# Layer 0 table merge: adding the second and third scatter tables into the accumulator by DMA, with smaller staging buffers

A Trainium2 kernel in raw Bass, reviewed for correctness before it was run.

## The reference

~~~python
import numpy as np
import jax
import jax.numpy as jnp
def _softmax(x, axis=-1):
    return jax.nn.softmax(x, axis=axis)
def _gelu(x):
    return jax.nn.gelu(x, approximate=True)
def _silu(x):
    return jax.nn.silu(x)
def _sigmoid(x):
    return jax.nn.sigmoid(x)
def _layernorm(x, axis=-1, eps=1e-05):
    m = jnp.mean(x, axis=axis, keepdims=True)
    v = jnp.var(x, axis=axis, keepdims=True)
    return (x - m) / jnp.sqrt(v + eps)
def _scatter_add(tgt, idx, src, axis=0):
    return tgt.at[idx].add(src)
def _segment_sum(src, seg, n):
    return jax.ops.segment_sum(src, seg, n)
kernel_name = 'mk_gnn_resnorm_d4_gnn_r16_92e58b'
def setup_inputs(seed: int=0):
    np.random.seed(seed)
    _w = jnp.asarray
    def _rec_inputs():
        import jax
        import jax.numpy as jnp
        _gk = jax.random.key(seed)
        x = 0.0002542 + 0.9999 * jax.random.normal(jax.random.fold_in(_gk, 1), (12500, 64), jnp.float32)
        src = jax.random.randint(jax.random.fold_in(_gk, 2), (400000,), 0, 12500, jnp.int32)
        dst = jnp.minimum((12500 * jax.random.uniform(jax.random.fold_in(_gk, 3), (400000,)) ** 2.0).astype(jnp.int32), 199999)
        _o = jnp.argsort(dst, stable=True)
        src = src[_o]
        dst = dst[_o]
        edge_type_2 = jax.random.randint(jax.random.fold_in(_gk, 13), (400000,), 0, 2, jnp.int32)
        edge_weight = jax.random.uniform(jax.random.fold_in(_gk, 14), (400000,), jnp.float32, 0.0, 0.999999)
        edge_weight_n2 = jax.random.uniform(jax.random.fold_in(_gk, 15), (400000,), jnp.float32, 0.0, 0.999999)
        return (x, src, dst, edge_type_2, edge_weight, edge_weight_n2)
    x, src, dst, edge_type_2, edge_weight, edge_weight_n2 = _rec_inputs()
    def _L0_gnn_setup():
        import jax, jax.numpy as jnp
        import numpy as np
        N_ENTITIES = 12500
        N_RELATIONS = 2
        EMBED_DIM = 64
        N_EDGES = 125000
        key = jax.random.key(seed)
        k1, k2, k3, k4, k5, k6, k7, k8 = jax.random.split(key, 8)
        edge_index = jax.random.randint(k1, (2, N_EDGES), 0, N_ENTITIES, dtype=jnp.int32)
        edge_type = jax.random.randint(k2, (N_EDGES,), 0, N_RELATIONS, dtype=jnp.int32)
        entity_emb = jax.random.normal(k3, (N_ENTITIES, EMBED_DIM), dtype=jnp.float32)
        relation_emb = jax.random.normal(k4, (N_RELATIONS, EMBED_DIM), dtype=jnp.float32)
        att_w = jax.random.normal(k5, (2 * EMBED_DIM, 1), dtype=jnp.float32) * 0.08
        att_b = jax.random.normal(k6, (1,), dtype=jnp.float32) * 0.08
        W_w = jax.random.normal(k7, (EMBED_DIM, EMBED_DIM), dtype=jnp.float32) * 0.12
        W_b = jax.random.normal(k8, (EMBED_DIM,), dtype=jnp.float32) * 0.12
        return {'edge_index': edge_index, 'edge_type': edge_type, 'entity_emb': entity_emb, 'relation_emb': relation_emb, 'att_w': att_w, 'att_b': att_b, 'W_w': W_w, 'W_b': W_b}
    _L0_gnn_all = _L0_gnn_setup()
    _L0_gnn_in = {k: v for k, v in _L0_gnn_all.items() if k in ('relation_emb', 'att_w', 'att_b', 'W_w', 'W_b')}
    del _L0_gnn_all
    def _L1_gnn_setup():
        import jax, jax.numpy as jnp
        import numpy as np
        N_NODES = 6250
        N_EDGES = 100000
        IN_FEATS = 64
        OUT_FEATS = 64
        key = jax.random.key(seed)
        k_x, k_src, k_dst, k_w = jax.random.split(key, 4)
        x = jax.random.normal(k_x, (N_NODES, IN_FEATS), dtype=jnp.float32)
        src = jax.random.randint(k_src, (N_EDGES,), 0, N_NODES, dtype=jnp.int64)
        dst = jax.random.randint(k_dst, (N_EDGES,), 0, N_NODES, dtype=jnp.int64)
        bound = 1.0 / np.sqrt(IN_FEATS)
        W = jax.random.uniform(k_w, (OUT_FEATS, IN_FEATS), dtype=jnp.float32, minval=-bound, maxval=bound)
        b = jnp.zeros((OUT_FEATS,), dtype=jnp.float32)
        return {'x': x, 'src': src, 'dst': dst, 'W': W, 'b': b}
    _L1_gnn_all = _L1_gnn_setup()
    _L1_gnn_in = {k: v for k, v in _L1_gnn_all.items() if k in ('W', 'b')}
    del _L1_gnn_all
    def _L2_gnn_setup():
        import jax, jax.numpy as jnp
        import numpy as np
        N_NODES = 3125
        N_EDGES = 100000
        N_FEAT = 64
        key = jax.random.key(seed)
        k1, k2, k3 = jax.random.split(key, 3)
        x = jax.random.normal(k1, (N_NODES, N_FEAT), dtype=jnp.float32)
        edge_index = jax.random.randint(k2, (2, N_EDGES), 0, N_NODES, dtype=jnp.int64)
        edge_weights = jax.random.uniform(k3, (N_EDGES,), dtype=jnp.float32)
        return {'x': x, 'edge_index': edge_index, 'edge_weights': edge_weights}
    _L2_gnn_all = _L2_gnn_setup()
    _L2_gnn_in = {k: v for k, v in _L2_gnn_all.items() if k in ()}
    del _L2_gnn_all
    def _L3_gnn_setup():
        import jax, jax.numpy as jnp
        import numpy as np
        N_NODES = 6250
        N_EDGES = 100000
        D_FEAT = 64
        key = jax.random.key(seed)
        k1, k2, k3, k4 = jax.random.split(key, 4)
        inputs = jax.random.normal(k1, (N_NODES, D_FEAT), dtype=jnp.float32)
        eidx = jax.random.randint(k2, (2, N_EDGES), 0, N_NODES, dtype=jnp.int32)
        enorm = jax.random.uniform(k3, (N_EDGES,), dtype=jnp.float32)
        esgn = jax.random.normal(k4, (N_EDGES,), dtype=jnp.float32)
        return {'inputs': inputs, 'eidx': eidx, 'enorm': enorm, 'esgn': esgn}
    _L3_gnn_all = _L3_gnn_setup()
    _L3_gnn_in = {k: v for k, v in _L3_gnn_all.items() if k in ()}
    del _L3_gnn_all
    return {'x': x, 'src': src, 'dst': dst, 'edge_type_2': edge_type_2, 'edge_weight': edge_weight, 'edge_weight_n2': edge_weight_n2, 'L0_gnn_relation_emb': _L0_gnn_in['relation_emb'], 'L0_gnn_att_w': _L0_gnn_in['att_w'], 'L0_gnn_att_b': _L0_gnn_in['att_b'], 'L0_gnn_W_w': _L0_gnn_in['W_w'], 'L0_gnn_W_b': _L0_gnn_in['W_b'], 'L1_gnn_W': _L1_gnn_in['W'], 'L1_gnn_b': _L1_gnn_in['b']}
def reference(x, src, dst, edge_type_2, edge_weight, edge_weight_n2, L0_gnn_relation_emb, L0_gnn_att_w, L0_gnn_att_b, L0_gnn_W_w, L0_gnn_W_b, L1_gnn_W, L1_gnn_b):
    import jax
    import jax.numpy as jnp
    def _L0_gnn_ref(edge_index, edge_type, entity_emb, relation_emb, att_w, att_b, W_w, W_b):
        import jax, jax.numpy as jnp
        import numpy as np
        N_ENTITIES = 12500
        N_RELATIONS = 2
        EMBED_DIM = 64
        N_EDGES = 125000
        head = entity_emb[edge_index[0]]
        tail = entity_emb[edge_index[1]]
        rel = relation_emb[edge_type]
        head_rel = jnp.concatenate([head, rel], axis=-1)
        att_scores = jax.nn.sigmoid(head_rel @ att_w + att_b)
        neighbor_emb = att_scores * tail
        aggr_emb = jax.ops.segment_sum(neighbor_emb, edge_index[0], num_segments=N_ENTITIES)
        return jnp.tanh(aggr_emb @ W_w.T + W_b)
    def _L1_gnn_ref(x, src, dst, W, b):
        import jax, jax.numpy as jnp
        import numpy as np
        N_NODES = 6250
        N_EDGES = 100000
        IN_FEATS = 64
        OUT_FEATS = 64
        n = x.shape[0]
        agg = jax.ops.segment_sum(x[src], dst, num_segments=n)
        deg = jax.ops.segment_sum(jnp.ones(src.shape, x.dtype), dst, num_segments=n)
        h = jnp.where(deg[:, None] > 0, agg, x)
        return h @ W.T + b
    def _L2_gnn_ref(x, edge_index, edge_weights):
        import jax, jax.numpy as jnp
        import numpy as np
        N_NODES = 3125
        N_EDGES = 100000
        N_FEAT = 64
        src = edge_index[0]
        tgt = edge_index[1]
        messages = x[src] * edge_weights[:, None]
        out = jax.ops.segment_sum(messages, tgt, num_segments=x.shape[0])
        return out
    def _L3_gnn_ref(inputs, eidx, enorm, esgn):
        import jax, jax.numpy as jnp
        import numpy as np
        N_NODES = 6250
        N_EDGES = 100000
        D_FEAT = 64
        sidx, tidx = (eidx[0], eidx[1])
        message = inputs[sidx] * (esgn * enorm)[:, None]
        res = jax.ops.segment_sum(message, tidx, num_segments=inputs.shape[0])
        return res
    edge_index = jnp.stack([src, dst])
    x = _layernorm(x + _L0_gnn_ref(edge_index, edge_type_2, x, L0_gnn_relation_emb, L0_gnn_att_w, L0_gnn_att_b, L0_gnn_W_w, L0_gnn_W_b), axis=-1)
    x = _layernorm(x + _L1_gnn_ref(x, src, dst, L1_gnn_W, L1_gnn_b), axis=-1)
    x = _layernorm(x + _L2_gnn_ref(x, edge_index, edge_weight), axis=-1)
    x = _layernorm(x + _L3_gnn_ref(x, edge_index, edge_weight, edge_weight_n2), axis=-1)
    return x
_drawn_inputs = setup_inputs
def setup_inputs(seed=0):
    import zlib
    import numpy as np
    out = dict(_drawn_inputs(seed))
    spreads = {'L1_gnn_b': (0.0, 0.1)}
    factors = {}
    for name, (base, spread) in spreads.items():
        noise = np.random.default_rng([zlib.crc32(name.encode()), seed]).standard_normal(out[name].shape)
        drawn = base * np.exp(spread * noise) if base else spread * noise
        out[name] = jnp.asarray(drawn.astype(out[name].dtype))
    for name, factor in factors.items():
        out[name] = (out[name] * factor).astype(out[name].dtype)
    return out
~~~

## The kernel before

This version passed the check below.

Parts that the change does not touch are left out, as marked.

~~~python
import concourse.bass as bass
from concourse import mybir
from concourse.alu_op_type import AluOpType as ALU
from contextlib import ExitStack
F32, I32, I16, BF16 = mybir.dt.float32, mybir.dt.int32, mybir.dt.int16, mybir.dt.bfloat16
ACT = mybir.ActivationFunctionType
AX = mybir.AxisListType
ds = bass.ds
P = 128
N, F, E = 12500, 64, 400000
C = E // P
GC = 5
NG = C // GC
Q = 125
CQ = C // Q
HQ = CQ // GC
GE = GC * P
T = (N + P - 1) // P
NP = T * P
LAST = N - (T - 1) * P
BT_ = 7
NB = T // BT_
BN = BT_ * P
KEYS = 2 * NP
ROWS = KEYS + P
EPS = 1e-5
NTAB = 3
XW = F + 1
CD = 1350
NT = (C - CD) // GC
G0 = CD // GC
D = 5
DT = D * T
WD = 64
WC = 94
FAR = 65536.0
NOWHERE = 1048576.0
R = 6
OHR = 3
BR = 10
PSD = 4
FZ = 14
# ... lines 43 to 45 left out
MSGS = 2
IDXS = 4
UZ = 5
PARTS = [(0, 200, (5,), 4), (200, 300, (3, 2), 4), (300, 500, (2, 2, 1), 4), (500, 700, (1, 1, 1, 1, 1), 3),
         (700, 1050, (1, 1, 1, 1, 1), 4), (1050, CD, (1, 1, 1, 1, 1), D)]
BLOCKS = [(g + sum(parts[:i]), k) for a, b, parts, _ in PARTS for g in range(a, b, GC) for i, k in enumerate(parts)]
NBLK = len(BLOCKS)
BLOCK_OF = [b for b, (_, k) in enumerate(BLOCKS) for _ in range(k)]
def rows_of(c):
    return next((d for _, b, _, d in PARTS if c < b), WD)
ROWS_OF = [rows_of(c) for c, _ in BLOCKS]
# ... lines 57 to 65 left out
SEGS, SEG_OF = segments(NBLK, WC, 4)
NSEG = len(SEGS) - 1
SEGS0, SEG_OF0 = segments(NB0, WD, 6)
NS0 = len(SEGS0) - 1
def slots(seg_of, block_cost, zone_cost, zones_per, slots_n, first):
    blocks_n, segs_n = len(seg_of), seg_of[-1] + 1
    per = (sum(block_cost) + segs_n * zones_per * zone_cost) / (slots_n - 6 - first)
    blocks, zones = [0], [0]
    b = z = 0
    spent = 0.0
    for n in range(slots_n):
        due = per * (n + 1 - first)
        while spent < due and z < segs_n * zones_per and b and z < zones_per * (seg_of[b - 1] + 1) and \
                (b == blocks_n or seg_of[b] != seg_of[b - 1]) and b == blocks[-1]:
# ... lines 80 to 89 left out
def trailing_slots(block_cost, zone_cost):
    work = []
    for s_ in range(NSEG + 1):
        blocks = list(range(SEGS[s_], SEGS[s_ + 1])) if s_ < NSEG else []
        zones = [(max(len(blocks) // 5, 2) + z * len(blocks) * 7 // (10 * FZ), z) for z in range(FZ if s_ else 0)]
        for i, b in enumerate(blocks):
            work += [(zone_cost, False) for at, _ in zones if at == i] + [(block_cost[b], True)]
        work += [(zone_cost, False) for at, _ in zones if at >= len(blocks)]
    per = sum(cost for cost, _ in work) / (NT - 6)
    blocks, zones = [0], [0]
    i, spent = 0, 0.0
    for n in range(NT):
        b, z = blocks[-1], zones[-1]
        while i < len(work) and spent < per * (n + 1):
            cost, is_block = work[i]
            if not is_block and z % FZ == 0 and zones[-1] < z:
# ... lines 106 to 114 left out
BLOCK_END, ZONE_END = trailing_slots(
    [max(0.17 * k * d, 0.12 * k * d + 0.14 * d + 0.2) for (_, k), d in zip(BLOCKS, ROWS_OF)], 1.5)
QD, QT = 170, 45
NQD, NQT = -(-CD // QD), -(-NT // QT)
def lists_in(per_layer, l, q):
    n = [2, 3, 3]
    return 16 * (sum(n[k] * len(range(q % 2, per_layer, 2)) for k in range(l)) + n[l] * (q // 2 + 1))
NU = -(-T // 4)
BLOCK0_END, ZONE0_END = slots(SEG_OF0, [0.13 * k * d + 0.24 * d for (_, k), d in zip(BLOCKS[:NB0], ROWS_OF)],
                              11.0, NU // UZ, NT0, 8)
def gathered(l, n):
    per_layer = (NT - n % R + R - 1) // R
    return (l * per_layer + n // R + 1) * 16 * GC
def padded(n):
    return -(-n // 8) * 8
ND, ND0, NTT = padded(NBLK), padded(NB0), padded(NT)
NCB = CD - C0
XB_AT = [min(n for n in range(NT0) if BLOCK0_END[n + 1] > SEGS0[s_]) for s_ in range(NS0)]
def landed(n):
    return [16 * (1 + len(range(k, n, NTAB))) for k in range(NTAB)]
def xw_loads(n):
    return 16 * sum(GC if G00 + m < G0 else 1 for m in range(n % 2, n + 1, 2))
SLICES = [(0, 28), (28, 56), (56, 84), (84, T)]
ACC_CLEARS = [(0, 8), (8, 12), (12, NB)]
def acc_cleared(l):
    return NB - 1 + len(ACC_CLEARS) * l
ZONES = [(z * T // FZ, (z + 1) * T // FZ) for z in range(FZ)]
def program(nc, x, src, dst, edge_type_2, edge_weight, edge_weight_n2, rel, att_w, att_b, W0, b0, W1, b1, out):
    ctx = ExitStack()
    with ctx:
        def sb(name, shape, dt=F32):
            return ctx.enter_context(nc.sbuf_tensor(name, shape, dt))
        def sem(name):
            return ctx.enter_context(nc.semaphore(name))
        tables = [nc.dram_tensor(f"table{k}", (ROWS, F), F32, kind="Internal").ap() for k in range(NTAB)]
        xt = [nc.dram_tensor(f"xt{l}", (NP, F), F32, kind="Internal").ap() for l in range(3)]
        key_rows = nc.dram_tensor("key_rows", (NG, GE), I16, kind="Internal").ap()
        cmin_d = nc.dram_tensor("cmin_d", (1, C), I32, kind="Internal").ap()
        base_d = nc.dram_tensor("base_d", (1, C), F32, kind="Internal").ap()
        bad_d = nc.dram_tensor("bad_d", (E,), F32, kind="Internal").ap()
        nbad_d = nc.dram_tensor("nbad_d", (1, 4 * NG), I32, kind="Internal").ap()
        nq_d = nc.dram_tensor("nq_d", (1, Q), F32, kind="Internal").ap()
        src_d, dst_d = (nc.dram_tensor(f"{n}_d", (P, C), F32, kind="Internal").ap() for n in ("src", "dst"))
        deg_d = nc.dram_tensor("deg_d", (1, NP), F32, kind="Internal").ap()
        w_d = nc.dram_tensor("w_d", (2, P, C), F32, kind="Internal").ap()
        AR = 11700
        mem = sb("mem", [P, AR + 2 * CQ * P + 4 * C])
        big = mem[:, AR:AR + 2 * CQ * P + 2 * C]
        src_i, dst_l = (mem[:, AR + 2 * CQ * P + k * C:AR + 2 * CQ * P + (k + 1) * C] for k in (2, 3))
        src_i = src_i.bitcast(I32)
        y = big[:, 0:2 * CQ * P]
        w1_c, w12_c = (big[:, 2 * CQ * P + k * C:2 * CQ * P + (k + 1) * C] for k in range(2))
        dinfo = sb("dinfo", [1, ND + ND0 + NTT + 64 + 32 + padded(NCB)], I16)
        xs = sb("xs", [P, T * XW])
        acc = sb("acc", [P, NP])
        arena = mem[:, 0:AR]
        key_f = arena[:, 0:C]
        same = arena[:, 3125:3765].bitcast(BF16)
# ... lines 173 to 182 left out
        zeros = arena[:, 8455:8455 + ROWS * F // P // 16]
        tsum = arena[:, 2910:2910 + BN]
        zb = [arena[:, at:at + BT_ * F] for at in (4702, 7390)]
        hb = [arena[:, at:at + BT_ * F] for at in (5150, 7838)]
        zT = [arena[0:F + 1, at:at + BN] for at in (3806, 6494)]
        GW = GC * XW
        gbuf = arena[:, 0:R * GW]
        OW = GC * WD
# ... lines 191 to 231 left out
        stat = sb("stat", [P, 3 * T])
        cmin = sb("cmin", [Q, CQ], I32)
        base_q = sb("base_q", [Q, CQ])
        nb_q = sb("nb_q", [Q, HQ])
        nq = sb("nq", [Q, 1])
        nb_i = sb("nb_i", [Q, HQ * 4], I32)
        wlim = sb("wlim", [Q, 1])
        epsc = sb("epsc", [P, 1])
        raw = [acc[0:Q, k * CQ * P:(k + 1) * CQ * P] for k in range(3)] + \
              [y[0:Q, k * CQ * P:(k + 1) * CQ * P] for k in range(2)]
        r_dst, r_src, r_key, r_w, r_w2 = raw
        key16 = acc[0:Q, 3 * CQ * P:3 * CQ * P + CQ * P // 2].bitcast(I16)
        cm_i = w1_c[0:1, :].bitcast(I32)
        cm_f = w12_c[0:1, :]
        brow = w1_c[0:1, :]
        bmin, segb, boff = (arena[0:1, 3125 + k * ND:3125 + k * ND + NBLK] for k in range(3))
        rows0 = 3125 + 3 * ND
        segb0, boff0 = (arena[0:1, rows0 + k * ND0:rows0 + k * ND0 + NB0] for k in range(2))
        gmin = arena[0:1, rows0 + 2 * ND0:rows0 + 2 * ND0 + NT]
        rows1 = rows0 + 2 * ND0 + NTT
        sbase, sbase0 = arena[0:1, rows1:rows1 + NSEG], arena[0:1, rows1 + 64:rows1 + 64 + NS0]
        nq_row = stat[0:1, 0:Q]
        STAGED = AR + 2 * CQ * P + 2 * NTAB * BN
        offs_i, offs0_i, cols_i, bases_i, bases0_i, cbase_i = (
            dinfo[:, sum(m[:k]):sum(m[:k + 1])] for m in [(ND, ND0, NTT, 64, 32, padded(NCB))] for k in range(6))
        si = y[:, 0:CD].bitcast(I32)
        badr = r_src
        kd = dst_l[:, 0:CD]
        nslo = src_i[:, 0:CD].bitcast(F32)
        nkt = key_f[:, 0:C0]
        DENSE_AT = 9730
        dense = [mem[:, DENSE_AT + p * WC * T:DENSE_AT + (p + 1) * WC * T] for p in range(2)]
        LISTS_AT = DENSE_AT + 2 * WC * T
        kd_q, nslo_q, wd_q, src_q, dst_q, wt_q = ([mem[:, at + p * n:at + (p + 1) * n] for p in range(2)] for n, at in (
            [(QD, LISTS_AT + 2 * k * QD) for k in range(3)] + [(QT * GC, LISTS_AT + 6 * QD + 2 * k * QT * GC) for k in range(3)]))
        assert LISTS_AT + 6 * (QD + QT * GC) <= AR + 2 * CQ * P + 4 * C
        win = big[:, 0:2 * WD * T]
        stage = [big[:, 2 * CQ * P + p * NTAB * BN:2 * CQ * P + (p + 1) * NTAB * BN] for p in range(2)]
        ps = ctx.enter_context(nc.psum_tensor("ps", [P, 4096], F32))
        BK = 512
        ps_bt = ps[0:WD, 0:GE]
        ps_m = ps[:, 2 * BK:2 * BK + GC * F]
        ps_pair = [ps[:, (3 + 2 * p) * BK:(5 + 2 * p) * BK] for p in range(2)]
        ps_tr0 = [ps[:, (3 + p) * BK:(4 + p) * BK] for p in range(2)]
        ps_s = [ps[:, (5 + p) * BK:(6 + p) * BK] for p in range(2)]
        ps_d = [ps[:, k * BK:k * BK + DT] for k in (0, 1, 2, 6)]
        ps_w = [ps[:, (3 + p) * BK:(3 + p) * BK + WD] for p in range(2)]
        ps_f = ps[:, 5 * BK:5 * BK + WC]
        ps_x = ps[:, 5 * BK + 2 * P:5 * BK + 3 * P]
        iota_p = ps[:, 7 * BK:7 * BK + DT]
        ps_T = [ps[0:F + 1, 4 * p * BK:4 * p * BK + BN] for p in range(2)]
        ps_B = ps_O = [ps[:, (2 + p) * BK:(2 + p) * BK + BT_ * F] for p in range(2)]
        ps_wt = ps[0:F, 6 * BK:6 * BK + 2 * F]
# ... lines 285 to 291 left out
        keyb_in = [sem(f"keyb_in{p}") for p in range(2)]
        xw_in = [sem(f"xw_in{p}") for p in range(2)]
        xb_in = [sem(f"xb_in{p}") for p in range(2)]
        same_done, bt_done, bts_done, m_done, msg_done, idx_done, rep_done = (sem(n) for n in (
            "same_done", "bt_done", "bts_done", "m_done", "msg_done", "idx_done", "rep_done"))
        scat = [sem(f"scat{k}") for k in range(NTAB)]
        blk0_done, lo0_done, lo0_step, blk0_sum, d0_add = (sem(n) for n in (
            "blk0_done", "lo0_done", "lo0_step", "blk0_sum", "d0_add"))
        at_ps, at_done, s_sum, s_add, cleared0, codes_done, xb_zero = (sem(n) for n in (
            "at_ps", "at_done", "s_sum", "s_add", "win_cleared", "codes_done", "xb_zero"))
        w_saved, keys_done, lists_saved, dense_zero = (sem(n) for n in (
            "w_saved", "keys_done", "lists_saved", "dense_zero"))
        dl_in, tl_in = ([sem(f"{n}{p}") for p in range(2)] for n in ("dl_in", "tl_in"))
        z_done, zt_ps = ([sem(f"{n}{l}") for l in range(2)] for n in ("z_done", "zt_ps"))
        zt_sb, b_done, own_add, deg_ps = (sem(n) for n in ("zt_sb", "b_done", "own_add", "deg_ps"))
        tab_sum, th_done, y_done = sem("tab_sum"), sem("th_done"), sem("y_done")
        tb_in = [sem(f"tb_in{p}") for p in range(2)]
        cmin_done, row_w, row_l, base_done, rows_done = (sem(n) for n in (
            "cmin_done", "row_w", "row_l", "base_done", "rows_done"))
        bad_done, bad_w, nb_done, nq_w, nq_l, tot_done = (sem(n) for n in (
            "bad_done", "bad_w", "nb_done", "nq_w", "nq_l", "tot_done"))
        passed = sem("passed")
        sum_done, e0, e0x, att_c, att_z = (sem(n) for n in ("sum_done", "e0", "e0x", "att_c", "att_z"))
        gath = [sem(f"gath{p}") for p in range(R)]
        blk_done, lo_done, blk_sum, d_add = ([sem(f"{n}{l}") for l in range(3)] for n in
                                             ("blk_done", "lo_done", "blk_sum", "d_add"))
        flush_done, cleared, f_add = ([sem(f"{n}{l}") for l in range(3)] for n in ("flush_done", "cleared", "f_add"))
        oh_done, agg_done, acc_add = ([sem(f"{n}{l}") for l in range(3)] for n in ("oh_done", "agg_done", "acc_add"))
        oh_plain, acc_zero, main_end = sem("oh_plain"), sem("acc_zero"), sem("main_end")
        lo_step = sem("lo_step")
        fix_free, fix_row, fix_ld, fix_g, fix_one, fix_mm = (sem(n) for n in (
# ... lines 323 to 350 left out
                self.eng.load(self.r, badg[:, ds(g * 4, 4)])
                return self.eng.snap(self.r[0], min_val=0, max_val=GE)
            def next(self):
                self.eng.reg_add(self.n, self.n, 1)
                return self.eng.snap(self.n, min_val=1, max_val=3 * C)
        x3 = xs[:, :].rearrange("p (j f) -> p j f", f=XW)
        def bc(ap, n, m):
            return ap.unsqueeze(2).to_broadcast([ap.shape[0], n, m])
        def columns(a):
            return a.rearrange("p (q t) -> p t q", t=CQ)
        lists = [(r_src, src_i), (r_key, key_f), (r_w, w1_c), (r_w2, w12_c), (r_dst, dst_l)]
        batches = [(a, t, min(4, CQ - t)) for a in range(5) for t in range(0, CQ, 4)]
        per_list = len(batches) // 5
        def ps_tr(b):
            return ps[:, (b % 4) * BK:(b % 4) * BK + 4 * Q].rearrange("p (t q) -> p t q", q=Q)
        def evacuated(b):
            return [(b + 1) // 2, b // 2]
        def evacuate(eng, copy, which, b0, b1):
            for b in range(b0, b1):
                if b % 2 == which:
                    a, t, n = batches[b]
                    eng.wait_ge(tr_done, b + 1)
                    copy(columns(lists[a][1][:, :])[:, t:t + n, :], ps_tr(b)[:, 0:n, :]).then_inc(ev[which], 1)
        win_x = win.rearrange("p (s x) -> p s x", s=T)
        @block.sync
        def _(sp):
            def rows(a):
                return a.rearrange("(q e) -> q e", q=Q)
            sp.dma_start(r_dst.bitcast(I32), rows(dst)).then_inc(ld_dst, 16)
            sp.dma_start(r_src.bitcast(I32), rows(src)).then_inc(ld_st, 16)
            sp.dma_start(r_key.bitcast(I32), rows(edge_type_2)).then_inc(ld_st, 16)
# ... lines 382 to 402 left out
            bases = Row(sp, "sp_s", bases0_i, N - WD)
            for n in range(NT0):
                g = G00 + n
                kw = rows_of(g * GC)
# ... lines 407 to 427 left out
                if n == 7:
# ... lines 429 to 434 left out
                    sp.dma_start(nq_row, nq_d).then_inc(nq_l, 16)
                for s_ in range(NS0):
                    if n == XB_AT[s_]:
                        if s_ >= 2:
                            sp.wait_ge(s_sum, NU * (s_ - 1))
                        at = bases.value(s_)
                        for t in range(2):
# ... lines 442 to 446 left out
            with sp.If(fix.total() > 0):
                for k in range(NTAB):
                    sp.wait_ge(scat[k], landed(NT0 * GC)[k])
                sp.wait_ge(f0_free, 1)
                sp.dma_start(badg, nbad_d).then_inc(f0_row, 16)
# ... lines 452 to 466 left out
            sp.sem_inc(passed, 1)
            for k in range(NTAB):
                sp.wait_ge(scat[k], landed(NT0 * GC)[k])
            sp.wait_ge(s_add, NU * NS0)
            sp.wait_ge(cleared0, NS0 * NU // UZ)
            def store(l, s_):
                lo, hi = SLICES[s_]
                sp.wait_ge(x_new, len(SLICES) * l + s_ + 1)
                whole = min(hi, T - 1) if l == 3 else hi
                to = out if l == 3 else xt[l]
                sp.dma_start(to[lo * P:whole * P, :].rearrange("(j p) f -> p j f", p=P),
                             x3[:, lo:whole, 0:F]).then_inc(x_out, 16)
            for b in range(NB):
                if b >= 2:
                    sp.wait_ge(sum_done, b - 1)
                for k in range(NTAB):
                    sp.dma_start(stage[b % 2][:, k * BN:(k + 1) * BN].rearrange("p (j f) -> p j f", f=2 * F),
                                 tables[k][b * 2 * BN:(b + 1) * 2 * BN, :].rearrange("(j p two) f -> p j (two f)", p=P, two=2)
                                 ).then_inc(tb_in[b % 2], 16)
                if b == 11:
                    store(0, 0)
            def load_dense(l, q):
                a, z = q * QD, min((q + 1) * QD, CD)
                sp.dma_start(kd_q[q % 2][:, 0:z - a], dst_d[:, a:z]).then_inc(dl_in[q % 2], 16)
                sp.dma_start(nslo_q[q % 2][:, 0:z - a], src_d[:, a:z]).then_inc(dl_in[q % 2], 16)
                if l:
                    sp.dma_start(wd_q[q % 2][:, 0:z - a], w_d[l - 1, :, a:z]).then_inc(dl_in[q % 2], 16)
            def load_tail(l, q):
                a, z = CD + q * QT * GC, min(CD + (q + 1) * QT * GC, C)
                sp.dma_start(src_q[q % 2][:, 0:z - a], src_d[:, a:z]).then_inc(tl_in[q % 2], 16)
                sp.dma_start(dst_q[q % 2][:, 0:z - a], dst_d[:, a:z]).then_inc(tl_in[q % 2], 16)
                if l:
                    sp.dma_start(wt_q[q % 2][:, 0:z - a], w_d[l - 1, :, a:z]).then_inc(tl_in[q % 2], 16)
            def load_first(l):
# ... lines 501 to 533 left out
            for l in range(4):
                if 0 < l < 3:
                    sp.wait_ge(main_end, l)
                    if l == 1:
                        sp.dma_start(deg_d, acc[F:F + 1, 0:NP]).then_inc(row_w, 16)
                        sp.wait_ge(row_w, 48)
                        sp.dma_start(degs, deg_d.rearrange("o (t p) -> (o t) p", p=P)).then_inc(row_l, 16)
                    load_first(l)
                for s_ in range(1 if l == 0 else 0, len(SLICES)):
                    store(l, s_)
                if l < 3:
                    load_rest(l)
                    fixup(l)
            sp.dma_start(out[(T - 1) * P:N, :], x3[0:LAST, T - 1, 0:F]).then_inc(x_out, 16)
            sp.wait_ge(x_out, (4 * len(SLICES) + 1) * 16)
        @block.gpsimd
        def _(pool):
# ... lines 551 to 566 left out
            pool.wait_ge(ld_w, 32)
            for k in range(NTAB):
                pool.dma_start(tables[k].rearrange("r f -> (r f)").rearrange("(p a b) -> p a b", p=P, a=16),
                               zeros.unsqueeze(1).to_broadcast([P, 16, ROWS * F // P // 16])).then_inc(scat[k], 16)
            for n in range(NT0):
                pool.wait_ge(msg_done, n + 1)
                pool.wait_ge(idx_done, n + 1)
                for k in range(GC):
                    i = n * GC + k
                    pool.wait_ge(scat[i % NTAB], landed(i)[i % NTAB])
                    pool.indirect_dma_start(
                        out=tables[i % NTAB][:, :],
                        out_offset=bass.IndirectOffsetOnAxis(ap=idx[:, i % (IDXS * GC):i % (IDXS * GC) + 1], axis=0),
                        in_=msg[:, i % (MSGS * GC) * F:(i % (MSGS * GC) + 1) * F], in_offset=None,
                        compute_op=ALU.add).then_inc(scat[i % NTAB], 16)
            fix = Fix(pool, "pool_f")
            pool.wait_ge(tot_done, 1)
            with pool.If(fix.total() > 0):
                pool.wait_ge(f0_row, 16)
                pool.wait_ge(scat[0], landed(NT0 * GC)[0])
                pool.reg_mov(fix.n, 0)
                with pool.Fori(0, NG) as g:
                    with pool.If(fix.group(g) > 0):
                        with pool.Fori(0, GC):
# ... lines 591 to 596 left out
                            pool.indirect_dma_start(
                                out=tables[0][:, :], out_offset=bass.IndirectOffsetOnAxis(ap=idx[:, 0:1], axis=0),
                                in_=fmsg, in_offset=None, compute_op=ALU.add).then_inc(f0_s, 16)
                    pool.sem_inc(passed, 1)
# ... lines 601 to 603 left out
                with pool.If(fix.total() > 0):
                    pool.wait_ge(fix_row, 16 * (l + 1))
                    with pool.Fori(0, NG) as g:
                        with pool.If(fix.group(g) > 0):
                            with pool.Fori(0, GC):
                                n = fix.next()
                                wait_alone(pool, fix_ld, pool.snap(n * 64, min_val=64, max_val=64 * 3 * C))
                                pool.indirect_dma_start(
                                    out=gbuf[:, 0:F], out_offset=None, in_=xt[l][:, :],
                                    in_offset=bass.IndirectOffsetOnAxis(ap=fcol[:, 0:1], axis=0)).then_inc(fix_g, 16)
                        pool.sem_inc(passed, 1)
                pool.sem_inc(passed, 1)
            pool.wait_ge(lists_saved, 32)
            def clear_acc(lo, hi):
                pool.memset(acc[0:F + 1, lo * BN:hi * BN], 0.0).then_inc(acc_zero, 1)
            for b in range(NB):
                first, second, third = (stage[b % 2][:, k * BN:(k + 1) * BN] for k in range(NTAB))
                pool.wait_ge(tb_in[b % 2], (b // 2 + 1) * (16 * NTAB))
                pool.tensor_tensor(first, first, second, ALU.add).then_inc(tab_sum, 1)
                pool.wait_ge(tab_sum, 2 * b + 1)
                pool.tensor_tensor(first, first, third, ALU.add).then_inc(tab_sum, 1)
                if b == 0:
                    pool.memset(mem[:, DENSE_AT:AR], 0.0).then_inc(dense_zero, 1)
                if b == 1:
                    pool.memset(mem[:, STAGED:LISTS_AT], 0.0).then_inc(dense_zero, 1)
                if b >= 2:
                    pool.wait_ge(sum_done, b - 1)
                    clear_acc(b - 2, b - 1)
            pool.wait_ge(sum_done, NB)
            clear_acc(NB - 2, NB)
            pool.memset(mem[:, AR + T * F:STAGED], 0.0).then_inc(dense_zero, 1)
            for l in range(3):
                if l:
                    for lo, hi in ACC_CLEARS:
                        pool.wait_ge(o_done[l - 1], hi)
                        clear_acc(lo, hi)
                pool.wait_ge(x_out, (l + 1) * len(SLICES) * 16)
                for n in range(NT):
                    if n >= R:
                        pool.wait_ge(agg_done[l], n - R + 1)
                    q = n // QT
                    if n % QT == 0:
                        pool.wait_ge(tl_in[q % 2], lists_in(NQT, l, q))
                    for k in range(GC):
                        o = (n % R) * GW + k * XW
# ... lines 649 to 654 left out
        def _(act):
# ... lines 656 to 662 left out
            act.wait_ge(const_done, 4)
            evacuate(act, act.copy, 1, 0, len(batches))
            def codes(i):
                if i >= BR // GC:
# ... lines 667 to 674 left out
                act.activation(at, at, ACT.Relu, bias=1.0, scale=-1.0).then_inc(lo0_done, 1)
            def codes_up_to(i, added):
                while i < C0 // GC and (i < BR // GC or BLOCK_OF[(i - BR // GC) * GC + GC - 1] < added):
                    codes(i)
                    i += 1
                return i
            def turned(u):
                act.wait_ge(at_ps, u + 1)
                if u >= 2:
                    act.wait_ge(s_sum, u - 1)
                w = min(4, T - u % NU * 4) * P
                act.copy(at_sb[u % 2][:, 0:w], ps_tr0[u % 2][:, 0:w]).then_inc(at_done, 1)
            def zone_clear0(z):
                i = z % (NU // UZ) * UZ * 4
                at = win[:, i * P:min(i + UZ * 4, T) * P]
                act.copy(at, zero_c[:, :].to_broadcast([P, at.shape[1]])).then_inc(cleared0, 1)
            code = 0
            for n in range(NT0):
                act.wait_ge(bt_done, n + 1)
                if n:
# ... lines 695 to 701 left out
                if n == 2:
                    act.wait_ge(codes_done, 1)
                    for k in range(NTAB):
                        act.wait_ge(scat[k], 16)
                if n >= 2:
                    code = codes_up_to(code, BLOCK0_END[n + 1])
                act.wait_ge(m_done, n + 1)
                if n >= MSGS:
                    for k in range(NTAB):
                        act.wait_ge(scat[k], landed((n - MSGS + 1) * GC)[k])
                o = n % MSGS * GC * F
                act.copy(msg[:, o:o + GC * F], ps_m).then_inc(msg_done, 1)
# ... lines 714 to 722 left out
            def tanh(b):
                act.wait_ge(b_done, b + 1)
                if b >= 2:
                    act.wait_ge(y_done, b - 1)
                act.activation(hb[b % 2], ps_B[b % 2], ACT.Tanh).then_inc(th_done, 1)
            def square(k, b):
                act.wait_ge(cen_done, k * NB + b + 1)
# ... lines 730 to 794 left out
        def _(pe):
# ... lines 796 to 810 left out
            last.then_inc(wt_ps, 1)
            pe.wait_ge(ev[0], evacuated(len(batches))[0])
            pe.wait_ge(ev[1], evacuated(len(batches))[1])
            pe.wait_ge(wt_done, 2)
            def block_sums0(b):
# ... lines 816 to 821 left out
                if s_:
                    pe.wait_ge(s_add, NU * s_)
                w = ROWS_OF[b] * T
                for k in range(parts):
# ... lines 826 to 841 left out
            def key_sums(u):
# ... lines 843 to 846 left out
                if u >= 2:
                    pe.wait_ge(s_add, u - 1)
                for k in range(min(4, T - 4 * i)):
                    last = pe.matmul(ps_s[u % 2][:, k * P:(k + 1) * P], at_sb[u % 2][:, k * P:(k + 1) * P], xb[s_ % 2],
# ... lines 851 to 897 left out
            def times_w0(b):
                pe.wait_ge(zt_sb, b + 1)
                if b >= 2:
                    pe.wait_ge(th_done, b - 1)
                for k in range(BT_):
                    last = pe.matmul(ps_B[b % 2][:, k * F:(k + 1) * F], zT[b % 2][:, k * P:(k + 1) * P], w0T[:, :],
# ... lines 904 to 926 left out
            for l in range(3):
                M = F + 1 if l == 0 else F
# ... lines 929 to 1009 left out
        def _(dve):
# ... lines 1011 to 1104 left out
            v.tensor_copy(w1T[0:F, :], ps_wt[:, F:2 * F]).then_inc(wt_done, 1)
            v.wait_ge(ev[0], evacuated(len(batches))[0])
            v.wait_ge(ev[1], evacuated(len(batches))[1])
            def keys0(n):
                v.wait_ge(keyb_in[n % 2], (n // 2 + 1) * 16)
# ... lines 1110 to 1125 left out
                if n >= IDXS:
                    for k in range(NTAB):
                        v.wait_ge(scat[k], landed((n - IDXS + 1) * GC)[k])
                o = n % IDXS * GC
                v.tensor_tensor(idx[:, o:o + GC], trash[:, :], key_f[:, (G00 + n) * GC:(G00 + n + 1) * GC],
# ... lines 1131 to 1176 left out
            def block_hots0(b):
# ... lines 1178 to 1185 left out
                ins.then_inc(blk0_done, 1)
            def hots0_up_to(b, added):
                while b < NB0 and (BLOCKS[b][0] + BLOCKS[b][1] <= BR or
                                   BLOCK_OF[BLOCKS[b][0] + BLOCKS[b][1] - 1 - BR] < added):
# ... lines 1190 to 1194 left out
            def block_add0(b):
                s_ = SEG_OF0[b]
                if b == SEGS0[s_]:
                    v.wait_ge(cleared0, s_ * (NU // UZ))
                rows = ROWS_OF[b]
                at = win_t[:, :, :, ds(offs0.value(b), rows)]
# ... lines 1201 to 1205 left out
            def key_add(u):
# ... lines 1207 to 1212 left out
                if s_:
                    v.wait_ge(s_add, u - NU + 1)
                v.wait_ge(s_sum, u + 1)
                if s_ == 0:
                    v.tensor_copy(at, ps_s[u % 2][:, 0:w]).then_inc(s_add, 1)
                else:
                    v.tensor_tensor(at, at, ps_s[u % 2][:, 0:w], ALU.add).then_inc(s_add, 1)
            yv = y[:, 0:T * F].rearrange("p (j f) -> p j f", f=F)
            xv = x3[:, :, 0:F]
            keys0(0)
            hot = 0
            for n in range(NT0):
                if n + 1 < NT0:
                    keys0(n + 1)
                if n == 0:
# ... lines 1228 to 1255 left out
                for b in range(BLOCK0_END[n], BLOCK0_END[n + 1]):
                    block_add0(b)
                    hot = hots0_up_to(hot, b + 1)
            v.wait_ge(msg_done, NT0)
            v.sem_inc(f0_free, 1)
            fix = Fix(v, "dve_f")
# ... lines 1262 to 1275 left out
                            v.sem_inc(f0_same, 1)
                            v.tensor_scalar(trash[:, 0:1], rep[:, 0:1], 1.0, trash_f[:, 0:1], ALU.is_gt, ALU.mult)
                            v.drain()
                            v.tensor_tensor(idx[:, 0:1], trash[:, 0:1], fkf, ALU.max)
                            wait_alone(v, f0_mm, n)
                            v.tensor_copy(fmsg, ps_x[:, 0:F])
                            v.drain()
                            v.sem_inc(f0_msg, 1)
                            v.sem_inc(f0_free, 1)
                    v.sem_inc(passed, 1)
            v.sem_inc(passed, 1)
            v.wait_ge(att_c, 2)
            for p in range(2):
                link(v.memset(zT[p][F:F + 1, :], 1.0))
            def table_sum(b):
                v.wait_ge(tab_sum, 2 * (b + 1))
                if b:
                    v.wait_ge(z_done[0], b)
                v.tensor_tensor(tsum, stage[b % 2][:, 0:BN], acc[:, b * BN:(b + 1) * BN], ALU.add).then_inc(sum_done, 1)
                v.wait_ge(sum_done, b + 1)
                t4 = tsum.rearrange("p (j t f) -> p j t f", t=2, f=F)
                a4 = att.rearrange("p (t j) -> p j t", t=2)[:, b * BT_:(b + 1) * BT_, :]
                v.tensor_tensor(t4, t4, a4.unsqueeze(3).to_broadcast([P, BT_, 2, F]), ALU.mult).then_inc(e0x, 1)
                v.wait_ge(e0x, b + 1)
                if b >= 2:
                    v.wait_ge(zt_ps[0], b - 1)
                v.tensor_tensor(zb[b % 2].rearrange("p (j f) -> p j f", f=F), t4[:, :, 0, :], t4[:, :, 1, :],
                                ALU.add).then_inc(z_done[0], 1)
            def tanh_plus_x(b):
                v.wait_ge(th_done, b + 1)
                v.tensor_tensor(yv[:, b * BT_:(b + 1) * BT_, :], hb[b % 2].rearrange("p (j f) -> p j f", f=F),
                                xv[:, b * BT_:(b + 1) * BT_, :], ALU.add).then_inc(y_done, 1)
                v.wait_ge(y_done, b + 1)
            mean, var, rstd = (stat[:, i * T:(i + 1) * T] for i in range(3))
            def centre(k, b):
# ... lines 1311 to 1318 left out
            def scales(k, b):
                for i, (lo, hi) in enumerate(SLICES):
                    if b == hi // BT_ - 1:
                        v.wait_ge(sd_done, k * len(SLICES) + i + 1)
                        link(v.reciprocal(rstd[:, lo:hi], var[:, lo:hi]))
                        v.tensor_tensor(xv[:, lo:hi, :], yv[:, lo:hi, :], bc(rstd[:, lo:hi], hi - lo, F),
# ... lines 1325 to 1339 left out
            def fixup(l, M):
                with v.If(fix.total() > 0):
# ... lines 1342 to 1344 left out
                    with v.Fori(0, NG) as g:
                        with v.If(fix.group(g) > 0):
                            with v.Fori(0, GC) as k:
# ... lines 1348 to 1354 left out
                                with v.Fori(0, T) as j:
# ... lines 1356 to 1365 left out
                                    wait_alone(v, fix_mm, v.snap(n * T + j + 1, min_val=1, max_val=3 * C * T + T))
                                    at = acc[0:M, ds(j * P, P)]
                                    v.tensor_tensor(at, at, ps_x[0:M, :], ALU.add)
                                v.drain()
# ... lines 1370 to 1372 left out
            for l in range(3):
                M = F + 1 if l == 0 else F
                blk_l = blk.bitcast(BF16) if l == 0 else blk
                v.wait_ge(x_new, (l + 1) * len(SLICES))
                if l == 0:
                    link(v.memset(gbuf.rearrange("p (k f) -> p k f", f=XW)[:, :, F:XW], 1.0))
# ... lines 1379 to 1412 left out
                def block_add(b, l=l):
# ... lines 1414 to 1422 left out
                    v.tensor_tensor(at, at, new, ALU.add).then_inc(d_add[l], 1)
                def flush_add(s_, added, l=l, M=M):
                    at = acc[0:M, ds(bases.value(s_), WC)]
                    v.wait_ge(acc_add[l], added)
                    v.wait_ge(flush_done[l], (s_ + 1) * FZ)
                    v.tensor_tensor(at, at, ps_f[0:M, :], ALU.add).then_inc(f_add[l], 1)
                def tail_add(n, flushed, l=l, M=M):
# ... lines 1430 to 1435 left out
                    v.tensor_tensor(at, at, ps_w[n % 2][0:M, :], ALU.add).then_inc(acc_add[l], 1)
                def hots_up_to(b, added):
                    while b < NBLK and (BLOCKS[b][0] + BLOCKS[b][1] <= BR or
                                        BLOCK_OF[BLOCKS[b][0] + BLOCKS[b][1] - 1 - BR] < added):
# ... lines 1440 to 1512 left out
_INS = ["x", "src", "dst", "edge_type_2", "edge_weight", "edge_weight_n2", "L0_gnn_relation_emb", "L0_gnn_att_w",
        "L0_gnn_att_b", "L0_gnn_W_w", "L0_gnn_W_b", "L1_gnn_W", "L1_gnn_b"]
def kernel(**inputs):
# ... lines 1516 to 1521 left out
    for name in _INS:
        a = _np.ascontiguousarray(inputs[name])
        arrays[f"in_{name}_dram"] = a
        args.append(nc.dram_tensor(f"in_{name}_dram", a.shape, _mybir.dt.from_np(a.dtype), kind="ExternalInput").ap())
    args.append(nc.dram_tensor("out_0_dram", (N, F), F32, kind="ExternalOutput").ap())
# ... lines 1527 to 1530 left out
~~~

## The change

After the layer 0 scatters, the three DRAM tables must be summed with the dense part held in `acc`. Previously SP staged all three tables and GpSimd added them elementwise. Now SP stages only table 0, and GpSimd issues accumulating DMAs that add tables 1 and 2 straight into `acc`, pipelined two blocks apart. This removes 28 GpSimd adds and shrinks the staging area by two thirds. DVE then adds the staged table 0 to `acc` as before.

~~~diff
--- before.py
+++ after.py
@@ -136,9 +136,9 @@
     return 16 * sum(GC if G00 + m < G0 else 1 for m in range(n % 2, n + 1, 2))
 SLICES = [(0, 28), (28, 56), (56, 84), (84, T)]
 ACC_CLEARS = [(0, 8), (8, 12), (12, NB)]
 def acc_cleared(l):
-    return NB - 1 + len(ACC_CLEARS) * l
+    return NB + len(ACC_CLEARS) * l
 ZONES = [(z * T // FZ, (z + 1) * T // FZ) for z in range(FZ)]
 def program(nc, x, src, dst, edge_type_2, edge_weight, edge_weight_n2, rel, att_w, att_b, W0, b0, W1, b1, out):
     ctx = ExitStack()
     with ctx:
@@ -250,9 +250,9 @@
         gmin = arena[0:1, rows0 + 2 * ND0:rows0 + 2 * ND0 + NT]
         rows1 = rows0 + 2 * ND0 + NTT
         sbase, sbase0 = arena[0:1, rows1:rows1 + NSEG], arena[0:1, rows1 + 64:rows1 + 64 + NS0]
         nq_row = stat[0:1, 0:Q]
-        STAGED = AR + 2 * CQ * P + 2 * NTAB * BN
+        STAGED = AR + 2 * CQ * P + 2 * BN
         offs_i, offs0_i, cols_i, bases_i, bases0_i, cbase_i = (
             dinfo[:, sum(m[:k]):sum(m[:k + 1])] for m in [(ND, ND0, NTT, 64, 32, padded(NCB))] for k in range(6))
         si = y[:, 0:CD].bitcast(I32)
         badr = r_src
@@ -265,9 +265,9 @@
         kd_q, nslo_q, wd_q, src_q, dst_q, wt_q = ([mem[:, at + p * n:at + (p + 1) * n] for p in range(2)] for n, at in (
             [(QD, LISTS_AT + 2 * k * QD) for k in range(3)] + [(QT * GC, LISTS_AT + 6 * QD + 2 * k * QT * GC) for k in range(3)]))
         assert LISTS_AT + 6 * (QD + QT * GC) <= AR + 2 * CQ * P + 4 * C
         win = big[:, 0:2 * WD * T]
-        stage = [big[:, 2 * CQ * P + p * NTAB * BN:2 * CQ * P + (p + 1) * NTAB * BN] for p in range(2)]
+        stage = [big[:, 2 * CQ * P + p * BN:2 * CQ * P + (p + 1) * BN] for p in range(2)]
         ps = ctx.enter_context(nc.psum_tensor("ps", [P, 4096], F32))
         BK = 512
         ps_bt = ps[0:WD, 0:GE]
         ps_m = ps[:, 2 * BK:2 * BK + GC * F]
@@ -303,9 +303,9 @@
             "w_saved", "keys_done", "lists_saved", "dense_zero"))
         dl_in, tl_in = ([sem(f"{n}{p}") for p in range(2)] for n in ("dl_in", "tl_in"))
         z_done, zt_ps = ([sem(f"{n}{l}") for l in range(2)] for n in ("z_done", "zt_ps"))
         zt_sb, b_done, own_add, deg_ps = (sem(n) for n in ("zt_sb", "b_done", "own_add", "deg_ps"))
-        tab_sum, th_done, y_done = sem("tab_sum"), sem("th_done"), sem("y_done")
+        tab_odd, th_done, y_done = sem("tab_odd"), sem("th_done"), sem("y_done")
         tb_in = [sem(f"tb_in{p}") for p in range(2)]
         cmin_done, row_w, row_l, base_done, rows_done = (sem(n) for n in (
             "cmin_done", "row_w", "row_l", "base_done", "rows_done"))
         bad_done, bad_w, nb_done, nq_w, nq_l, tot_done = (sem(n) for n in (
@@ -362,8 +362,14 @@
         batches = [(a, t, min(4, CQ - t)) for a in range(5) for t in range(0, CQ, 4)]
         per_list = len(batches) // 5
         def ps_tr(b):
             return ps[:, (b % 4) * BK:(b % 4) * BK + 4 * Q].rearrange("p (t q) -> p t q", q=Q)
+        def table_rows(k, b):
+            return tables[k][b * 2 * BN:(b + 1) * 2 * BN, :].rearrange("(j p two) f -> p j (two f)", p=P, two=2)
+        second_in = [(scat[p], landed(NT0 * GC)[p]) for p in range(2)]
+        third_in = [(scat[2], landed(NT0 * GC)[2]), (tab_odd, 0)]
+        def added(b):
+            return 16 * (b // 2 + 1)
         def evacuated(b):
             return [(b + 1) // 2, b // 2]
         def evacuate(eng, copy, which, b0, b1):
             for b in range(b0, b1):
@@ -478,12 +484,9 @@
                              x3[:, lo:whole, 0:F]).then_inc(x_out, 16)
             for b in range(NB):
                 if b >= 2:
                     sp.wait_ge(sum_done, b - 1)
-                for k in range(NTAB):
-                    sp.dma_start(stage[b % 2][:, k * BN:(k + 1) * BN].rearrange("p (j f) -> p j f", f=2 * F),
-                                 tables[k][b * 2 * BN:(b + 1) * 2 * BN, :].rearrange("(j p two) f -> p j (two f)", p=P, two=2)
-                                 ).then_inc(tb_in[b % 2], 16)
+                sp.dma_start(stage[b % 2].rearrange("p (j f) -> p j f", f=2 * F), table_rows(0, b)).then_inc(tb_in[b % 2], 16)
                 if b == 11:
                     store(0, 0)
             def load_dense(l, q):
                 a, z = q * QD, min((q + 1) * QD, CD)
@@ -615,23 +618,35 @@
                 pool.sem_inc(passed, 1)
             pool.wait_ge(lists_saved, 32)
             def clear_acc(lo, hi):
                 pool.memset(acc[0:F + 1, lo * BN:hi * BN], 0.0).then_inc(acc_zero, 1)
-            for b in range(NB):
-                first, second, third = (stage[b % 2][:, k * BN:(k + 1) * BN] for k in range(NTAB))
-                pool.wait_ge(tb_in[b % 2], (b // 2 + 1) * (16 * NTAB))
-                pool.tensor_tensor(first, first, second, ALU.add).then_inc(tab_sum, 1)
-                pool.wait_ge(tab_sum, 2 * b + 1)
-                pool.tensor_tensor(first, first, third, ALU.add).then_inc(tab_sum, 1)
-                if b == 0:
+            for k in range(NTAB):
+                pool.wait_ge(scat[k], landed(NT0 * GC)[k])
+            pool.wait_ge(s_add, NU * NS0)
+            def add_table(k, b, done):
+                pool.dma_start(acc[:, b * BN:(b + 1) * BN].rearrange("p (j f) -> p j f", f=2 * F), table_rows(k, b),
+                               accum_op=ALU.add).then_inc(done[0], 16)
+            for step in range(NB + 4):
+                b = step - 2
+                if step < NB:
+                    add_table(1, step, second_in[step % 2])
+                if 0 <= b < NB:
+                    done = second_in[b % 2]
+                    pool.wait_ge(done[0], done[1] + added(b))
+                    if b >= 2:
+                        done = third_in[b % 2]
+                        pool.wait_ge(done[0], done[1] + added(b - 2))
+                    add_table(2, b, third_in[b % 2])
+                if step == 2:
                     pool.memset(mem[:, DENSE_AT:AR], 0.0).then_inc(dense_zero, 1)
-                if b == 1:
+                if step == 3:
                     pool.memset(mem[:, STAGED:LISTS_AT], 0.0).then_inc(dense_zero, 1)
-                if b >= 2:
-                    pool.wait_ge(sum_done, b - 1)
-                    clear_acc(b - 2, b - 1)
+                if 0 <= step - 5 < NB - 2:
+                    pool.wait_ge(sum_done, step - 4)
+                    clear_acc(step - 5, step - 4)
             pool.wait_ge(sum_done, NB)
-            clear_acc(NB - 2, NB)
+            for b in range(NB - 2, NB):
+                clear_acc(b, b + 1)
             pool.memset(mem[:, AR + T * F:STAGED], 0.0).then_inc(dense_zero, 1)
             for l in range(3):
                 if l:
                     for lo, hi in ACC_CLEARS:
@@ -1287,12 +1302,14 @@
             v.wait_ge(att_c, 2)
             for p in range(2):
                 link(v.memset(zT[p][F:F + 1, :], 1.0))
             def table_sum(b):
-                v.wait_ge(tab_sum, 2 * (b + 1))
+                v.wait_ge(tb_in[b % 2], added(b))
+                done = third_in[b % 2]
+                v.wait_ge(done[0], done[1] + added(b))
                 if b:
                     v.wait_ge(z_done[0], b)
-                v.tensor_tensor(tsum, stage[b % 2][:, 0:BN], acc[:, b * BN:(b + 1) * BN], ALU.add).then_inc(sum_done, 1)
+                v.tensor_tensor(tsum, stage[b % 2], acc[:, b * BN:(b + 1) * BN], ALU.add).then_inc(sum_done, 1)
                 v.wait_ge(sum_done, b + 1)
                 t4 = tsum.rearrange("p (j t f) -> p j t f", t=2, f=F)
                 a4 = att.rearrange("p (t j) -> p j t", t=2)[:, b * BT_:(b + 1) * BT_, :]
                 v.tensor_tensor(t4, t4, a4.unsqueeze(3).to_broadcast([P, BT_, 2, F]), ALU.mult).then_inc(e0x, 1)
~~~

## The check

The check is the build for the chip, then a run in the instruction-level simulator with its race detector on. The run must end, and the outputs must be finite and agree with the reference within bounds. The ways it can end:

A. it passes
B. a data race: two accesses to the same memory (SBUF, PSUM or DRAM) that nothing orders, a PSUM bank conflict among them
C. a semaphore race: a wait that different increments can meet, or an increment or clear that is not ordered with a wait and can change what the wait sees
D. deadlock or hang: instructions wait on each other for ever, whether the build finds the cycle, the simulator stops, or the run times out
E. NaN or inf turns up in an output or on the way
F. wrong values: finite, but they differ from the reference by more than the check allows
G. a read of memory that was never written or still holds another tile's data, or an access out of bounds
H. the build refuses the kernel: no space, an operand or instruction that the hardware rules do not allow, or a check of the builder such as low-precision accumulation
I. the chip stops the program with an error

## The review, before the run

Sizes: T = 98, NB = 14 and BN = 896. One block is `acc[:, b*BN:(b+1)*BN]`, or 7 runs of 128 floats per partition, which matches `table_rows`.

**Semaphores of the second-table adds (least trusted).** `add_table(1, step, second_in[step % 2])` is the first action of a step. The step then waits for block `b = step - 2` on `second_in[b % 2]`. Because `b` and `step` have the same parity, this is the same semaphore.

- Step 0 issues block 0 on `scat[0]`, and step 1 issues block 1 on `scat[1]`.
- Step 2 issues block 2 on `scat[0]`. No wait on block 0's add has run yet.
- Only then does the pool wait for `scat[0] >= base + 16`.

Blocks 0 and 2 are then in flight together, and up to 32 increments can arrive against a wait for 16. The pattern repeats at every step from 2 to 13. At step s, the earlier waits cover second-table adds only up to block s-3, which has the other parity. The `third_in` and `sum_done` waits concern older blocks still. Nothing proves that block s-2 has landed before block s is issued.

The Trainium skill's "DMA: Bandwidth & Descriptors" describes this case. A DMA's 16 increments come from engines that finish independently, so a later DMA's early completions can fill the count of an earlier one. It asks for one semaphore per in-flight slot, and this loop needs three or a wait before the issue.

The consequence reaches the data. `add_table(2, b, ...)` read-modify-writes the same `acc` block as the unfinished `add_table(1, b, ...)`, and an addition could be lost.

**Semaphores of the third-table adds.** Before block b is issued, `done[1] + added(b - 2)` is awaited on the same semaphore. Only one add per semaphore is in flight, so DVE's wait in `table_sum` is sound. The second-table adds lack this guard.

**Reuse of `scat`.** The pool waits for all `landed(NT0 * GC)` values before the first add. Earlier waits by SP, ACT and DVE cannot depend on the new increments. The fix-up scatters use `f0_s` and do not shift the base. Counts rise by only 7 * 16 = 112 above the range already in use.

**`tb_in`.** There is now one DMA per block. SP waits for `sum_done >= b - 1` before reusing a slot, and DVE waits for `16 * (b // 2 + 1)`. Safe.

**`acc` before the adds.** `s_add >= NU * NS0` covers the last `key_add`. Safe.

**`acc` clears.** Block step-5 is cleared after `sum_done >= step - 4`, which is after DVE read it. Steps 5 to 16 give 12 clears and the tail gives 2. The total of 14 agrees with `NB + len(ACC_CLEARS) * l`.

**Zeroing of the dense area.** `STAGED` is now 11700 + 6400 + 1792 = 19892, and `stage` ends exactly there. The memset at step 3 covers 19892 to 28154, which overlaps `win` up to 24244. ACT clears `win` in `zone_clear0`. The pool no longer inherits SP's wait on `cleared0` through `tb_in`. The slot planner reserves six slots at the end, so the last zone should precede later ACT message copies. The pool waits for those through `msg_done`. Ordering therefore appears to hold, but through hidden lines, so some risk remains.

**Final memset.** `AR + T * F` to `STAGED` is cleared after `sum_done >= NB`, so no stage read is left.

**Deadlock.** `table_sum(b)` needs the third-table add issued at step b+2. The pool first waits for that sum at step b+5. SP advances on `sum_done`. No cycle is visible.

**Build.** An accumulating DMA on the GpSimd queue is allowed, with fp32 on both sides and no cast. `added` is also a parameter name in several helpers, which merely shadows it. Each DMA has 512-byte runs and names each destination element once.

**Numerics.** Only the order of fp32 sums changes.

Chances: A 0.14, B 0.08, C 0.69, D 0.02, E 0.01, F 0.02, G 0.01, H 0.03, I 0.00.

Forecast: C.

## The result

The version failed with a semaphore race.

~~~text
SemaphoreRace: Pool (I-16553) waits for semaphore $130 scat0 >= 11376, which can be met by Pool (I-16549) (incremented it to 11376) and also by Pool (I-16551) (incremented it to 11392): on hardware the wait may pass after either.
~~~

## The repair

A later version passed the same check. Against the failing version:

~~~diff
--- before.py
+++ after.py
@@ -621,27 +621,27 @@
                 pool.memset(acc[0:F + 1, lo * BN:hi * BN], 0.0).then_inc(acc_zero, 1)
             for k in range(NTAB):
                 pool.wait_ge(scat[k], landed(NT0 * GC)[k])
             pool.wait_ge(s_add, NU * NS0)
             def add_table(k, b, done):
                 pool.dma_start(acc[:, b * BN:(b + 1) * BN].rearrange("p (j f) -> p j f", f=2 * F), table_rows(k, b),
                                accum_op=ALU.add).then_inc(done[0], 16)
             for step in range(NB + 4):
                 b = step - 2
-                if step < NB:
-                    add_table(1, step, second_in[step % 2])
                 if 0 <= b < NB:
                     done = second_in[b % 2]
                     pool.wait_ge(done[0], done[1] + added(b))
                     if b >= 2:
                         done = third_in[b % 2]
                         pool.wait_ge(done[0], done[1] + added(b - 2))
                     add_table(2, b, third_in[b % 2])
+                if step < NB:
+                    add_table(1, step, second_in[step % 2])
                 if step == 2:
                     pool.memset(mem[:, DENSE_AT:AR], 0.0).then_inc(dense_zero, 1)
                 if step == 3:
                     pool.memset(mem[:, STAGED:LISTS_AT], 0.0).then_inc(dense_zero, 1)
                 if 0 <= step - 5 < NB - 2:
                     pool.wait_ge(sum_done, step - 4)
                     clear_acc(step - 5, step - 4)
             pool.wait_ge(sum_done, NB)
             for b in range(NB - 2, NB):
~~~

## Which parts matter

Each of these was run through the same check:

- only the part of the repair at lines 630 to 631 (from `if step < NB:`) of the failing version: deadlocked ("DeadlockException: Deadlock detected! / simulate(): machine quiescent with 46 timeline(s) still parked — deadlock: /   core 0 I-121730: parked on SemWait { wait: SyncWait { sync_type: semaphore, id: 132, ant_name: Some("scat2"), wait_mode: sem_ge_imm, wait_value: Some(11360), wait_reg: None }, receive_overhead_ns: 7 }")
- only the part of the repair at lines 639 to 639 (from `if step == 2:`) of the failing version: failed with a data race ("RaceCondition: Single-core race (core 0) / READ(acc) without proper synchronization with prior op WRITE(acc) that updates scat0 to 11376, but this READ only waited on scat0 >= 11360. Both are SDMA packets (numbered per (queue, engine) ring, over the whole run, in the order their producers registered them): prior is packets on SWDGE queue 0 (qPoolDynamic) engines 0,1,2,3,4,5,6,7,8,9,10,11,12,13,14,15 (#2128 on engine 0); current is packets on SWDGE queue 0 (qPoolDynamic) engines 0,1,2,3,4,5,6,7,8,9,10,11,12,13,14,15 (#2129 on engine 0): same ring (engine ")

## Why

**The fault.** In the failing version each step of the pool loop issues its second-table add first:

`if step < NB:`
`    add_table(1, step, second_in[step % 2])`

Only afterwards does it wait for the add issued two steps earlier:

`done = second_in[b % 2]`
`pool.wait_ge(done[0], done[1] + added(b))`

Since `b = step - 2`, both statements use the same semaphore.

**The arithmetic.** The base of `scat[0]` is `landed(NT0 * GC)[0]`. The insertion-only run prints a wait on `scat0` for 11360, which is that base.

1. Step 0 adds block 0 of table 1 and carries `scat0` to 11376.
2. Step 1 uses `scat1`.
3. Step 2 adds block 2 of table 1 and carries `scat0` to 11392.
4. Step 2 then waits for 11360 + `added(0)` = 11360 + 16 = 11376.

Both DMAs can be in flight at the wait, because no statement before step 2's issue waits for block 0. So the count of 11376 can be made up of increments from both. This is the tool's message: the wait for 11376 can be met by the increment to 11376 and by the one to 11392. The same order of statements recurs at every step from 2 to 13. From step 14 there is no new issue. The tool named only one wait.

**Why the repair works.** It moves the two issuing lines below the wait and below `add_table(2, b, third_in[b % 2])`. At step 2, block 2's increments cannot exist until the wait for 11376 has passed, so only block 0 can meet it. At every later step, at most one second-table add is outstanding on each of the two semaphores. This orders the DMAs themselves, so it is a cure and not a way of silencing the check. Blocks `step - 1` and `step` may still overlap, on different semaphores.

**What the partial runs decide.** The two hunks are one move, and each fails alone.

- With only the removal, no second-table add is issued. In pool order, step 2's wait for `scat0` comes before `add_table(2, b, third_in[b % 2])`, so the pool stops there and never issues a third-table add. On the DVE, `table_sum` waits for `third_in[b % 2]`. The printed parked wait, `scat2` for 11360, fits block 0 there. `landed` counts every third scatter. With `scat0`'s base at 11360 and a scatter count that is a multiple of 5, the count is 2125 and `scat2`'s base is 11344. 11344 + 16 = 11360. The message does not name the engine.
- With only the insertion, each block of table 1 is added twice. At step 0, two adds of block 0 follow each other on `scat0` with nothing between them. The second reads `acc` while the first, which updates `scat0` to 11376, has been awaited only to 11360. The message says this.

**What is not involved.** The smaller `stage`, the new `STAGED`, `acc_cleared`, the clears, the memsets and the guard on third-table adds are unchanged by the repair, and the repaired version passes.

**Not settled.** A third semaphore for the second-table adds, chosen by `step % 3` and with wait counts to match, should also remove the ambiguity (not run). No run shows whether the simulator's values would have been wrong.

## On a chip

It could do harm. The Trainium skill's "DMA: Bandwidth & Descriptors" says that two DMAs in flight on one semaphore can satisfy a wait before the earlier has fully landed, and that an accumulate overlapping another write of the same bytes can lose a write. By the code, `add_table(2, b, ...)` could then overlap an unfinished `add_table(1, b, ...)` on the same `acc` block and lose part of one table's contribution; no chip run is shown, and how often this would happen is unknown.

## The review in hindsight

The review forecast the right letter and the right place. The step that decided it was noticing that `b` and `step` have the same parity, then listing in program order what had been issued and awaited on `second_in[0]`: "Step 2 issues block 2 on `scat[0]`. No wait on block 0's add has run yet."

The comparison with the third-table adds helped. There, the wait for `added(b - 2)` on the same semaphore stands before the issue, so the missing guard on the second-table adds stood out. The review also offered the cure that was used, "a wait before the issue".

The review left the ordering of the dense-area memset against `win` partly open, because the deciding lines were hidden. Those lines are unchanged in the version that passed, so this check raises nothing there.

## What to carry to other kernels

When a pipeline alternates between two DMA semaphores, count the transfers outstanding on each one at the moment of every wait. With two semaphores and a distance of two, check that something waits for transfer n-2 before transfer n is issued; with the issue first and no other such wait, three transfers can be in flight and the wait is ambiguous. Where an accumulating DMA follows another on the same bytes, such a wait also guards the data, so check it as a memory ordering and not only as a count.
